# A change to a kernel

A Trainium2 kernel in Tile. Each change is traced through the code before it is run; then its result is given, and at the end why.

## The inputs

From the reference program:

~~~python
kernel_name = 'mk_macaron_d1_jaxref_r8_0da64a'
_drawn_inputs = setup_inputs
def setup_inputs(seed: int=0):
    np.random.seed(seed)
    _w = jnp.asarray
    def _L0_attn_setup():
        import jax, jax.numpy as jnp
        import numpy as np
        BATCH, SEQ, D_EMBED, N_HEADS, D_HEAD = (1, 256, 128, 16, 64)
        MASK_VAL = 10000000000.0
        key = jax.random.key(seed)
        ks = jax.random.split(key, 5)
        s = 1.0 / np.sqrt(D_EMBED).astype(np.float32)
        return {'x': jax.random.normal(ks[0], (BATCH, SEQ, D_EMBED), jnp.float32), 'W_Q': jax.random.normal(ks[1], (N_HEADS, D_HEAD, D_EMBED), jnp.float32) * s, 'W_K': jax.random.normal(ks[2], (N_HEADS, D_HEAD, D_EMBED), jnp.float32) * s, 'W_V': jax.random.normal(ks[3], (N_HEADS, D_HEAD, D_EMBED), jnp.float32) * s, 'W_O': jax.random.normal(ks[4], (N_HEADS, D_EMBED, D_HEAD), jnp.float32) * s}
    _L0_attn_in = _L0_attn_setup()
    def _L0_ffn_setup():
        import jax, jax.numpy as jnp
        import numpy as np
        NEG_INF = jnp.float32(-1000000000.0)
        def _router(x, Wr, br, top_k=2):
            logits = jnp.einsum('bsd,de->bse', x, Wr) + br
            _, top_idx = jax.lax.top_k(logits, top_k)
            num_experts = logits.shape[-1]
            mask = jnp.any(top_idx[..., None] == jnp.arange(num_experts), axis=-2)
            sparse_logits = jnp.where(mask, logits, NEG_INF)
            weights = jax.nn.softmax(sparse_logits, axis=-1)
            return (weights, top_idx, mask)
        key = jax.random.key(seed)
        ks = jax.random.split(key, 8)
        B, S, D, E, H = (4, 256, 128, 8, 512)
        sd = 1.0 / np.sqrt(D)
        sh = 1.0 / np.sqrt(H)
        x = jax.random.normal(ks[0], (B, S, D), dtype=jnp.float32)
        Wr = jax.random.normal(ks[1], (D, E), dtype=jnp.float32) * sd
        br = jnp.zeros((E,), dtype=jnp.float32)
        W1 = jax.random.normal(ks[2], (E, D, H), dtype=jnp.float32) * sd
        b1 = jnp.zeros((E, H), dtype=jnp.float32)
        W2 = jax.random.normal(ks[3], (E, H, D), dtype=jnp.float32) * sh
        b2 = jnp.zeros((E, D), dtype=jnp.float32)
        return {'x': x, 'Wr': Wr, 'br': br, 'W1': W1, 'b1': b1, 'W2': W2, 'b2': b2}
    _L0_ffn_in = _L0_ffn_setup()
    _d = {'L0_attn_x': _L0_attn_in['x'], 'L0_attn_W_Q': _L0_attn_in['W_Q'], 'L0_attn_W_K': _L0_attn_in['W_K'], 'L0_attn_W_V': _L0_attn_in['W_V'], 'L0_attn_W_O': _L0_attn_in['W_O'], 'L0_ffn_Wr': _L0_ffn_in['Wr'], 'L0_ffn_br': _L0_ffn_in['br'], 'L0_ffn_W1': _L0_ffn_in['W1'], 'L0_ffn_b1': _L0_ffn_in['b1'], 'L0_ffn_W2': _L0_ffn_in['W2'], 'L0_ffn_b2': _L0_ffn_in['b2']}
    _x0 = _d['L0_attn_x']
    _d['L0_attn_x'] = jax.random.normal(jax.random.fold_in(jax.random.key(seed), 1), (8, 512, 128), dtype=_x0.dtype)
    del _x0
    return _d
def setup_inputs(seed=0):
    import zlib
    import numpy as np
    out = dict(_drawn_inputs(seed))
    spreads = {'L0_ffn_br': (0.0, 0.1), 'L0_ffn_b1': (0.0, 0.1), 'L0_ffn_b2': (0.0, 0.1)}
    factors = {}
    for name, (base, spread) in spreads.items():
        noise = np.random.default_rng([zlib.crc32(name.encode()), seed]).standard_normal(out[name].shape)
        drawn = base * np.exp(spread * noise) if base else spread * noise
        out[name] = jnp.asarray(drawn.astype(out[name].dtype))
    for name, factor in factors.items():
        out[name] = (out[name] * factor).astype(out[name].dtype)
    return out
~~~

## The kernel

This version passes the check below. Parts that the changes do not touch are left out, as marked.

~~~python
from contextlib import ExitStack, nullcontext
import concourse.bass as bass
import concourse.tile as tile
from concourse import bass_isa, mybir
from concourse._compat import with_exitstack
F32 = mybir.dt.float32
F16 = mybir.dt.float16
BF = mybir.dt.bfloat16
I32 = mybir.dt.int32
AF = mybir.ActivationFunctionType
ALU = mybir.AluOpType
AX = mybir.AxisListType
PSUM = bass.MemoryType.PSUM
DRAM = bass.MemoryType.DRAM
NB, SEQ, D = 8, 512, 128
NH, DH = 16, 64
NE, HID = 8, 512
TS = SEQ // 128
WCOLS = 4 * HID
EPS = 1e-5
NEG = -1e9
PSC = 2.0 ** 14
PAIRS = ((0, 0), (1, 0), (0, 1))
FIRST, LAST = 0, NB - 1
FFN1 = [[1, 2], [3, 4, 5, 6, 7]]
FFN2 = [[0, 1, 2], [3, 4], [5, 6]]
ROOM = {"a": [[1, 2], [0, 1, 2], [5, 6]], "b": [[3, 4, 5, 6, 7], [3, 4]]}
AHEAD = 4
def drain(steps):
    for _ in steps:
        pass
class Kernel:
    def __init__(self, ctx, tc, a):
        self.ctx, self.tc, self.nc, self.a = ctx, tc, tc.nc, a
        self.groups = 0
        self.wdma = []
        self.pool_gate = None
    def pool(self, name, bufs, **kw):
        return self.ctx.enter_context(self.tc.tile_pool(name=name, bufs=bufs, **kw))
    def constants(self):
        nc = self.nc
        c = self.pool("const", 1)
        self.c = c
        self.zero = c.tile([128, 2 * D], F16, name="zero")
        nc.vector.memset(self.zero, 0.0)
        maskf = c.tile([128, 128], F32, name="maskf")
# ... lines 47 to 51 left out
        self.mask = c.tile([128, 512], BF, name="mask")
        nc.vector.memset(self.mask, 0.0)
        nc.vector.tensor_copy(self.mask[:, 384:], maskf)
        low = c.tile([128, 128], F32, name="low")
# ... lines 56 to 60 left out
        self.lowb = c.tile([128, 128], BF, name="lowb")
        nc.vector.tensor_copy(self.lowb, low)
        self.onesb = c.tile([128, 128], BF, name="onesb")
        nc.vector.memset(self.onesb, 1.0)
        self.center = c.tile([128, 128], F32, name="center")
        nc.gpsimd.memset(self.center, -1.0 / D)
        nc.gpsimd.affine_select(
            out=self.center, in_=self.center, pattern=[[-1, 128]], compare_op=ALU.not_equal,
            fill=1.0 - 1.0 / D, base=0, channel_multiplier=1,
        )
        self.onesp = c.tile([1, 128], F32, name="onesp")
        nc.vector.memset(self.onesp, 1.0 / D)
        self.r8 = c.tile([128, NE], F32, name="r8")
        for e in range(NE):
            nc.vector.memset(self.r8[:, e : e + 1], float(NE - e))
        self.tri = c.tile([128, NE, NE], F32, name="tri")
        nc.vector.memset(self.tri, 0.0)
        self.tri128 = c.tile([128, NE, NE], F32, name="tri128")
# ... lines 79 to 83 left out
        ji = c.tile([24, 64], I32, name="ji")
        nc.gpsimd.iota(ji, pattern=[[1, 64]], base=0, channel_multiplier=0)
        self.jf = c.tile([24, 64], F32, name="jf")
        nc.vector.tensor_copy(self.jf, ji)
        pi = c.tile([24, 1], I32, name="pi")
        nc.gpsimd.iota(pi, pattern=[[0, 1]], base=0, channel_multiplier=1)
        self.later = c.tile([24, 2], F32, name="later")
# ... lines 91 to 95 left out
        self.pf = c.tile([24, 1], F32, name="pf")
        nc.vector.tensor_copy(self.pf, pi)
        self.one_hot = c.tile([3 * NE, NE], BF, name="one_hot")
        nc.vector.tensor_scalar(self.one_hot, self.jf[:, 0:NE], self.pf, None, ALU.is_equal)
        self.pick = c.tile([3 * NE, NE], BF, name="pick")
        nc.vector.tensor_scalar(
            self.pick, self.jf[:, 0:NE], self.pf, 1.0 / D, ALU.is_equal, ALU.mult
        )
    def warm_up(self):
        ps = self.mtile([128, 2 * D], "ps_0")
        for _ in range(20):
            self.nc.tensor.matmul(ps, lhsT=self.zero[:, 0:D], rhs=self.zero, start=True, stop=True)
    def pools(self):
        self.small = self.pool("small", 4)
        self.mid = self.pool("mid", 2)
        self.xp = self.pool("x", 5)
        self.rowp = self.pool("rows", 7)
        self.pm = self.pool("pm", 2, space=PSUM)
        self.psS = self.pool("psS", 2, space=PSUM)
        self.psH = self.pool("psH", 1, space=PSUM)
        self.psZ = self.pool("psZ", 2, space=PSUM)
        self.pyf = self.pool("pyf", 1, space=PSUM)
# ... lines 118 to 122 left out
        self.by = self.pool("by", 2)
# ... lines 124 to 126 left out
        self.x2d = self.dram.tile([NB, 128, TS, D], F32, name="x2d")
        self.A = self.c.tile([128, 2, NH, D], F16, name="A")
        self.wv = self.c.tile([128, 2, NH * DH], F16, name="wvs")
        self.wo = self.c.tile([128, 2, 8, D], F16, name="wos")
        self.room = {
            k: self.dram.tile([max(8 * len(p) + NE - 1 for p in v) * 128, 2 * D], F16, name="xs" + k)
            for k, v in ROOM.items()
        }
    def mtile(self, shape, name):
        return self.pm.tile(shape, F32, name=name, tag="m")
    def rtile(self, shape, name):
        if self.wide:
            return self.mtile(shape, name)
        return self.psH.tile(shape, F32, name=name, tag="h")
    def all_max(self, cols, name):
        ar = self.c.tile([128, cols.shape[1]], F32, name=name + "ar")
        self.nc.gpsimd.partition_all_reduce(ar, cols, 128, bass_isa.ReduceOp.max)
        return ar
    def powers(self, m, p, r):
        nc = self.nc
        nc.vector.tensor_scalar(m, m, 2.0 ** -100, None, ALU.max)
        nc.vector.tensor_scalar(
            p.bitcast(I32), m.bitcast(I32), 0x7F800000, None, ALU.bitwise_and
        )
        nc.vector.reciprocal(r, p)
    def split(self, hi, lo, w, scale):
        nc = self.nc
        nc.scalar.activation(hi, w, AF.Copy, scale=scale)
        nc.vector.scalar_tensor_tensor(lo, w, scale, hi, ALU.mult, ALU.subtract)
    def load_x(self, b, again=False):
        t = self.xp.tile([128, TS, D], F32, name="x")
        src = self.x2d[b] if again else self.a["x"][b].rearrange("(t p) d -> p t d", p=128)
        self.nc.sync.dma_start(out=t, in_=src)
        self.x[b] = t
    def load_weights(self, st):
        nc, a = self.nc, self.a
        w = {}
        w["wr"] = st.tile([128, NE], F32, name="wr")
        w["br"] = st.tile([1, NE], F32, name="br")
        w["b1"] = st.tile([3 * NE, HID], F32, name="b1")
        w["b2"] = st.tile([3 * NE, D], F32, name="b2")
        nc.sync.dma_start(out=w["wr"], in_=a["Wr"])
        nc.sync.dma_start(out=w["br"], in_=a["br"])
        nc.sync.dma_start(out=w["b1"], in_=a["b1"].unsqueeze(0).to_broadcast([3, NE, HID]))
        nc.sync.dma_start(out=w["b2"], in_=a["b2"].unsqueeze(0).to_broadcast([3, NE, D]))
        w["w1"] = [st.tile([128, 2, HID], F32, name=f"w1{g}", tag=f"w1{g}") for g in range(4)]
        w["w2"] = [st.tile([128, 2, 4, D], F32, name=f"w2{g}") for g in range(4)]
        for g in range(4):
            e = slice(2 * g, 2 * g + 2)
            nc.sync.dma_start(out=w["w1"][g], in_=a["W1"][e].rearrange("e d h -> d e h"))
        self.load_w2(w, 0, 3)
        return w
    def load_w2(self, w, first, last):
        for g in range(first, last):
            self.nc.sync.dma_start(
                out=w["w2"][g],
                in_=self.a["W2"][2 * g : 2 * g + 2].rearrange("e (q p) d -> p e q d", p=128),
            )
    def load_more_weights(self, st, w):
        nc, a = self.nc, self.a
        self.load_w2(w, 3, 4)
        w["wq"] = st.tile([DH, NH, D], F32, name="wq")
        w["wk"] = st.tile([DH, NH, D], F32, name="wk")
        nc.sync.dma_start(out=w["wq"], in_=a["WQ"].rearrange("a h e -> h a e"))
        nc.sync.dma_start(out=w["wk"], in_=a["WK"].rearrange("a h e -> h a e"))
    def load_last_weights(self, st, w):
        nc, a = self.nc, self.a
        w["wv"] = st.tile([128, NH * DH], F32, name="wv", tag="w10")
        w["wo"] = st.tile([128, 8, D], F32, name="wo", tag="w11")
        nc.sync.dma_start(out=w["wv"], in_=a["WV"])
        nc.sync.dma_start(out=w["wo"], in_=a["WO"].rearrange("(g p) e -> p g e", p=128))
    def maximum(self, out, src):
        self.nc.vector.tensor_reduce(out, src, AX.X, ALU.max, apply_absolute_value=True)
    def thirds(self, parts, w):
        nc = self.nc
        for k in range(3):
            nc.scalar.copy(parts, w)
            if k < 2:
                nc.vector.scalar_tensor_tensor(
                    w, parts, self.later[:, k : k + 1], w, ALU.mult, ALU.add
                )
    def bound(self, out, junk, w):
        return self.nc.scalar.activation(junk, w, AF.Abs, accum_out=out).ins
    def router_weights(self, st, w):
        nc, c = self.nc, self.c
        ps = self.mtile([128, NE], "ps_wr")
        nc.tensor.matmul(ps, lhsT=self.center, rhs=w["wr"], start=True, stop=False)
        nc.tensor.matmul(ps, lhsT=self.onesp, rhs=w["br"], start=False, stop=True)
        mx = st.tile([128, 1], F32, name="mxr")
        self.maximum(mx, ps)
        p = c.tile([128, 1], F32, name="p_r")
        s = c.tile([128, 1], F32, name="s_r")
        self.powers(self.all_max(mx, "r"), p, s)
        nc.vector.tensor_scalar(s, s, 2.0 ** 5, None, ALU.mult)
        self.u_r = c.tile([128, 1], F32, name="u_r")
        nc.vector.tensor_scalar(self.u_r, p, 2.0 ** -7, None, ALU.mult)
        self.wr = c.tile([128, 2, NE], F16, name="wrs")
        self.split(self.wr[:, 0, :], self.wr[:, 1, :], ps, s)
    def ffn_weights(self, st, w):
        nc, c = self.nc, self.c
        self.wd = self.dram.tile([NE, 128, WCOLS], F16, name="wd")
        mx = st.tile([128, 9], F32, name="mx")
        nc.vector.memset(mx[:, 4:5], 0.0)
        self.maximum(mx[0:NE, 4:5], w["b1"][0:NE])
        nc.vector.tensor_scalar(mx[0:NE, 4:5], mx[0:NE, 4:5], 1.0 / D, None, ALU.mult)
        b1 = st.tile([3 * NE, HID], BF, name="b1s")
        self.thirds(b1, w["b1"])
        self.b2 = c.tile([3 * NE, D], BF, name="b2s")
        b2 = st.tile([3 * NE, D], BF, name="b2p")
        self.thirds(b2, w["b2"])
        for g in range(4):
            self.maximum(mx[:, g : g + 1], w["w1"][g].rearrange("p e h -> p (e h)"))
        wst = [st.tile([128, 2, WCOLS], F16, name=f"wst{g}") for g in range(4)]
        for g in range(4):
            last_bound = self.bound(
                mx[:, 5 + g : 6 + g], wst[g][:, 0, 1024:2048],
                w["w2"][g].rearrange("p e q d -> p (e q d)"),
            )
        where = [(self.psS, "s"), (self.psS, "s"), (self.psZ, "z"), (self.psZ, "z"),
                 (self.psH, "h"), (self.pyf, "y"), (self.pm, "m"), (self.pm, "m")]
        w1c = []
        for e, (pool, tag) in enumerate(where):
            ps = pool.tile([128, HID], F32, name="ps_w1", tag=tag)
            nc.tensor.matmul(
                ps, lhsT=self.center, rhs=w["w1"][e // 2][:, e % 2, :], start=True, stop=False
            )
            nc.tensor.matmul(
                ps, lhsT=self.pick[:, e : e + 1].to_broadcast([3 * NE, 128]), rhs=b1,
                start=False, stop=True,
            )
            w1c.append(ps)
        s = c.tile([128, 2], F32, name="s_f")
        p = c.tile([128, 2], F32, name="p_f")
        for k, (cols, e) in enumerate((((0, 5), 3), ((5, 9), 12))):
            ar = self.all_max(mx[:, cols[0] : cols[1]], f"f{k}")
            m = st.tile([128, 1], F32, name=f"m{k}")
            nc.vector.tensor_reduce(m, ar, AX.X, ALU.max)
            self.powers(m, p[:, k : k + 1], s[:, k : k + 1])
            nc.vector.tensor_scalar(s[:, k : k + 1], s[:, k : k + 1], 2.0 ** e, None, ALU.mult)
            if k == 0:
                for e in range(NE):
                    we = wst[e // 2][:, e % 2]
                    with self.behind(last_bound if e >= 3 else None):
                        self.split(we[:, 0:512], we[:, 512:1024], w1c[e], s[:, 0:1])
        self.u_y = c.tile([128, 1], F32, name="u_y")
        nc.vector.tensor_scalar(
            self.u_y, p[:, 0:1], 2.0 ** -18, p[:, 1:2], ALU.mult, ALU.mult
        )
        s_y = c.tile([128, 1], F32, name="s_y")
        nc.vector.tensor_scalar(s_y, s[:, 0:1], 4.0, s[:, 1:2], ALU.mult, ALU.mult)
        nc.vector.tensor_scalar(self.b2, b2, s_y[0 : 3 * NE, :], None, ALU.mult)
        for g in range(4):
            w2e = w["w2"][g].rearrange("p e q d -> p e (q d)")
            self.split(wst[g][:, :, 1024:1536], wst[g][:, :, 1536:2048], w2e, s[:, 1:2])
            self.last_wd = nc.sync.dma_start(
                out=self.wd[2 * g : 2 * g + 2].rearrange("e p c -> p e c"), in_=wst[g]
            ).ins
        return [wst[e // 2][:, e % 2] for e in range(NE)]
    def attn_weights(self, st, w):
        nc, c = self.nc, self.c
        A = [st.tile([128, 8, D], F32, name="A32", tag=f"w1{2 + g}") for g in range(2)]
        mx = st.tile([128, 6], F32, name="mx2")
        for g in range(4):
            ps = self.mtile([128, 4, D], "ps_a")
            for j in range(4):
                h = 4 * g + j
                nc.tensor.matmul(
                    ps[:, j, :], lhsT=w["wk"][:, h, :], rhs=w["wq"][:, h, :], start=True, stop=True
                )
            nc.scalar.copy(A[g // 2][:, g % 2 * 4 : g % 2 * 4 + 4, :], ps)
        for g in range(4):
            Ag = A[g // 2][:, g % 2 * 4 : g % 2 * 4 + 4]
            self.maximum(mx[:, 2 + g : 3 + g], Ag.rearrange("p h d -> p (h d)"))
        self.maximum(mx[:, 0:1], w["wv"])
        self.maximum(mx[:, 1:2], w["wo"].rearrange("p g e -> p (g e)"))
        ar = self.all_max(mx, "a")
        nc.vector.tensor_reduce(ar[:, 2:3], ar[:, 2:6], AX.X, ALU.max)
        p = c.tile([128, 3], F32, name="p_a")
        r = c.tile([128, 3], F32, name="r_a")
        self.powers(ar[:, 0:3], p, r)
        self.rho = c.tile([128, 1], F32, name="rho")
        nc.vector.tensor_scalar(self.rho, p[:, 2:3], 2.0 ** -10, 1.0, ALU.mult, ALU.max)
        rr = c.tile([128, 1], F32, name="rr")
        nc.vector.reciprocal(rr, self.rho)
        s = c.tile([128, 3], F32, name="s_a")
        nc.vector.tensor_scalar(s[:, 0:1], r[:, 0:1], 2.0 ** 7, rr, ALU.mult, ALU.mult)
        nc.vector.tensor_scalar(s[:, 1:2], r[:, 1:2], 2.0 ** 12, None, ALU.mult)
        nc.vector.tensor_scalar(s[:, 2:3], r[:, 2:3], 2.0 ** 5, None, ALU.mult)
        self.u_a = c.tile([128, 1], F32, name="u_a")
        nc.vector.tensor_scalar(self.u_a, p[:, 2:3], 2.0 ** -8, rr, ALU.mult, ALU.mult)
        nc.vector.tensor_scalar(self.u_a, self.u_a, rr, None, ALU.mult)
        self.u_o = c.tile([128, 1], F32, name="u_o")
        nc.vector.tensor_scalar(
            self.u_o, p[:, 0:1], 2.0 ** -19, p[:, 1:2], ALU.mult, ALU.mult
        )
        self.split(self.wv[:, 0], self.wv[:, 1], w["wv"], s[:, 0:1])
        for g in range(2):
            h = slice(8 * g, 8 * g + 8)
            self.split(self.A[:, 0, h], self.A[:, 1, h], A[g], s[:, 2:3])
        self.split(self.wo[:, 0], self.wo[:, 1], w["wo"], s[:, 1:2])
    def stats(self, seqs, shift):
        nc, g = self.nc, self.nc.gpsimd
        n = TS * len(seqs)
        with self.tc.high_priority(offset=1500) if self.urgent else nullcontext():
            st = self.small.tile([128, n, 6], F32, name=f"bst{n}", bufs=3 if n == TS else 1)
            mv = self.small.tile([128, n, 2], F32, name=f"bmv{n}", bufs=3 if n == TS else 1)
# ... lines 333 to 337 left out
            v, r, t2 = (
                self.small.tile([128, n], F32, name=f"{k}{n}", bufs=3 if n == TS else 1)
# ... lines 340 to 361 left out
    def norm(self, b, st):
        nc, x, g = self.nc, self.x[b], self.nc.gpsimd
        mean, r = st[b]
        with self.tc.high_priority(offset=1500) if self.urgent else nullcontext():
            xn = self.mid.tile([128, TS, D], F32, name="xn")
# ... lines 367 to 377 left out
    def enter(self, piece, i, b, st=None):
        nc = self.nc
        xn = self.norm(b, st or self.stats([b], shift=True))
        rows = self.rowp.tile([128, TS, 2, D], F16, name="rows")
        piece["rows"].append(rows)
        nc.scalar.copy(rows[:, :, 0, :], xn)
        e = nc.vector if self.early else nc.gpsimd
        e.tensor_tensor(rows[:, :, 1, :], xn, rows[:, :, 0, :], ALU.subtract)
        xt = self.mid.tile([128, TS, 2, D], F16, name="xrt", bufs=3)
        self.last_enter = nc.sync.dma_start_transpose(
            xt.rearrange("p t l d -> p (t l) d"), rows.rearrange("p t l d -> p (t l d)")
        ).ins
        piece["xrt", i] = xt
    def logits(self, piece, i, b):
        nc, xt = self.nc, piece["xrt", i]
        ps = self.rtile([128, TS, NE], "ps_r")
        for t in range(TS):
            for k, (wl, xl) in enumerate(((0, 0), (1, 0), (0, 1))):
                nc.tensor.matmul(
                    ps[:, t, :], lhsT=xt[:, t, xl, :], rhs=self.wr[:, wl, :],
                    start=(k == 0), stop=(k == 2),
                )
        nc.vector.tensor_scalar(
            piece["logits"][:, TS * i : TS * i + TS, :], ps, self.u_r, None, ALU.mult
        )
    def open_piece(self, seqs, name):
        T = TS * len(seqs)
        nblk = 2 * T + NE - 1
        lp = self.routep
        piece = {
            "seqs": seqs, "T": T, "nblk": nblk, "rows": [], "name": name,
            "logits": lp.tile([128, T, NE], F32, name="lg" + name),
            "w": lp.tile([128, T, 2], F32, name="w" + name),
            "pos": lp.tile([128, T, 2], I32, name="pos" + name),
            "eid": lp.tile([1, nblk], I32, name="eid" + name),
            "sel": lp.tile([3 * NE, nblk], BF, name="sel" + name),
            "xs": self.room[next(k for k in ROOM if seqs in ROOM[k])][0 : nblk * 128, :],
            "ys": self.dram.tile([nblk * 128, D], F32, name="ys" + name),
        }
        piece["send"], piece["work"] = self.scatter(piece), self.blocks(piece)
        return piece
    def clear(self, k, first, last):
        r = self.room[k][first * 128 : last * 128, :].rearrange("(p r) c -> p r c", p=128)
        self.nc.sync.dma_start(
            out=r, in_=self.zero.unsqueeze(1).to_broadcast([128, last - first, 2 * D])
        )
    def behind(self, ins):
        return nullcontext() if ins is None else self.tc.issue_after(ins)
    def top_two(self, L, T):
# ... lines 427 to 429 left out
        m = [tp.tile([128, T], F32, name=f"tm{k}") for k in range(2)]
        oh = [tp.tile(shape, F32, name=f"oh{k}") for k in range(2)]
        v = tp.tile(shape, F32, name="tv")
        iv = tp.tile([128, T], F32, name="ti")
        src = L
        for k in range(2):
# ... lines 436 to 440 left out
            if k == 0:
                src = tp.tile(shape, F32, name="tl2")
                nc.vector.scalar_tensor_tensor(src, oh[0], -3e38, L, ALU.mult, ALU.add)
        return m, oh, r8
    def shares(self, m, T, out):
        nc, tp = self.nc, self.top
        mm = tp.tile([128, T], F32, name="mm")
        nc.vector.tensor_scalar(mm, m[0], NEG, None, ALU.max)
        ex = tp.tile([128, 3, T], F32, name="ex")
# ... lines 450 to 453 left out
        den = tp.tile([128, T], F32, name="tden")
# ... lines 455 to 460 left out
    def dense(self, b, piece, weights):
        nc, x = self.nc, self.x[b]
        xt = piece["xrt", 0]
        m, oh, _ = self.top_two(piece["logits"], TS)
        w2 = self.top.tile([128, TS, 2], F32, name="w2")
        self.shares(m, TS, w2)
        shape = [128, TS, NE]
        wt = self.top.tile(shape, F32, name="wts")
        for k in range(2):
            wide = w2[:, :, k : k + 1].to_broadcast(shape)
            nc.vector.tensor_tensor(oh[k], oh[k], wide, ALU.mult)
        nc.vector.tensor_tensor(wt, oh[0], oh[1], ALU.add)
        def first(n):
            e, q = divmod(n, 4)
            w = weights(e)
            pool, tag = ((self.psS, "s"), (self.psZ, "z"))[n // 2 % 2]
            hps = pool.tile([128, 512], F32, name="hps", tag=tag)
            for k, (wl, xl) in enumerate(PAIRS):
                nc.tensor.matmul(
                    hps, lhsT=w[:, wl * 512 + q * 128 : wl * 512 + q * 128 + 128],
                    rhs=xt[:, :, xl, :], start=(k == 0), stop=(k == 2),
                )
            h = self.bh.tile([128, 2, 512], F16, name="h")
            nc.scalar.activation(h[:, 0, :], hps, AF.Relu)
            nc.vector.scalar_tensor_tensor(
                h[:, 1, :], hps, 0.0, h[:, 0, :], ALU.max, ALU.subtract
            )
            return h
        count = 4 * NE
        h = {n: first(n) for n in range(2)}
        for n in range(count):
            if n + 2 < count:
                h[n + 2] = first(n + 2)
            e, q = divmod(n, 4)
            w = weights(e)
            if q == 0:
                pool, tag = ((self.pyf, "y"), (self.psH, "h"))[e % 2]
                y = pool.tile([128, TS, D], F32, name="yps", tag=tag)
                nc.tensor.matmul(
                    y, lhsT=self.one_hot[:, e : e + 1].to_broadcast([3 * NE, 128]),
                    rhs=self.b2.unsqueeze(1).to_broadcast([3 * NE, TS, D]),
                    start=True, stop=False,
                )
            for t in range(TS):
                for k, (wl, hl) in enumerate(PAIRS):
                    c = 1024 + wl * 512 + q * 128
                    nc.tensor.matmul(
                        y[:, t, :], lhsT=h[n][:, hl, t * 128 : t * 128 + 128],
                        rhs=w[:, c : c + 128], start=False, stop=(q == 3 and k == 2 and t == TS - 1),
                    )
            del h[n]
            if q == 3:
                for t in range(TS):
                    nc.vector.scalar_tensor_tensor(
                        x[:, t, :], y[:, t, :], wt[:, t, e : e + 1], x[:, t, :],
                        ALU.mult, ALU.add,
                    )
            yield
    def dispatch(self, piece):
        nc, tc = self.nc, self.tc
        T, nblk, L = piece["T"], piece["nblk"], piece["logits"]
        tp = self.top
        shape = [128, T, NE]
        m, oh, r8 = self.top_two(L, T)
        M = tp.tile([128, T + 1, NE], BF, name="tM")
        nc.vector.tensor_tensor(M[:, 0:T, :], oh[0], oh[1], ALU.add)
        nc.vector.memset(M[:, T, :], 0.0)
        yield
        ps = self.rtile([128, T + 1, NE], "ps_k")
        nc.tensor.matmul(ps, lhsT=self.lowb, rhs=M, start=True, stop=False)
        for t in range(T):
            nc.tensor.matmul(
                ps[:, t + 1 :, :], lhsT=self.onesb,
                rhs=M[:, t, :].unsqueeze(1).to_broadcast([128, T - t, NE]),
                start=False, stop=(t == T - 1),
            )
        nb = tp.tile([128, NE], F32, name="nbk")
        nc.vector.tensor_scalar(nb, ps[:, T, :], 1.0 / 128, 63.5 / 128, ALU.mult, ALU.add)
        nc.vector.tensor_scalar(nb, nb, 2.0 ** 23, -(2.0 ** 23), ALU.add, ALU.add)
        tt = tp.tile([128, NE, NE], F32, name="ttri")
        wide = nb.unsqueeze(1).to_broadcast([128, NE, NE])
        nc.vector.tensor_tensor(tt, self.tri128, wide, ALU.mult)
        base = tp.tile([128, NE], F32, name="base")
        nc.vector.tensor_reduce(base, tt, AX.X, ALU.add)
        v = tp.tile(shape, F32, name="tv")
        R = tp.tile(shape, F32, name="tl2")
        nc.vector.tensor_tensor(R, ps[:, 0:T, :], base.unsqueeze(1).to_broadcast(shape), ALU.add)
        pf = tp.tile([128, T, 2], F32, name="pf")
        for k in range(2):
            nc.vector.tensor_tensor(v, oh[k], R, ALU.mult)
            nc.vector.tensor_reduce(pf[:, :, k], v, AX.X, ALU.add)
        nc.vector.tensor_copy(piece["pos"], pf)
        ti = tp.tile([128, NE, NE], F32, name="ttri2")
        nc.vector.tensor_tensor(ti, self.tri, wide, ALU.mult)
        incl = tp.tile([128, NE], F32, name="incl")
        nc.vector.tensor_reduce(incl, ti, AX.X, ALU.add)
        K = 3 * NE
        ge = tp.tile([K, nblk, NE], BF, name="ge")
        nc.vector.tensor_tensor(
            ge, self.jf[:, 0:nblk].unsqueeze(2).to_broadcast([K, nblk, NE]),
            incl[0:K, :].unsqueeze(1).to_broadcast([K, nblk, NE]), ALU.is_ge,
        )
        ef = tp.tile([K, nblk], F32, name="ef")
        nc.vector.tensor_reduce(ef, ge, AX.X, ALU.add)
        nc.vector.tensor_scalar(ef, ef, NE - 1.0, None, ALU.min)
        nc.vector.tensor_copy(piece["eid"], ef[0:1, :])
        nc.vector.tensor_scalar(piece["sel"], ef, self.pf, None, ALU.is_equal)
        self.shares(m, T, piece["w"])
    def scatter(self, piece):
# ... lines 570 to 587 left out
    def fetch(self, piece, j):
# ... lines 589 to 592 left out
        if j % 4 == 0:
            n = min(4, nblk - j)
            xt = self.bx.tile([128, 2, 512], F16, name="xt")
# ... lines 596 to 605 left out
        wt = self.bw.tile([128, WCOLS], F16, name="wt")
        ins = nc.sync.dma_start(
            out=wt, in_=self.wd[bass.ds(e, 1)].rearrange("o p c -> (o p) c")
        )
        self.wdma.append(ins.ins)
        piece["wt", j] = wt
    def hidden(self, piece, j):
# ... lines 613 to 616 left out
        hps = (self.psS if self.wide else self.psH).tile(
# ... lines 618 to 627 left out
        h = self.bh.tile([128, 2, 512], F16, name="h")
# ... lines 629 to 633 left out
    def blocks(self, piece):
# ... lines 635 to 641 left out
        for j in range(nblk):
# ... lines 643 to 645 left out
            if j % 4 == 0:
                yps = self.pyf.tile([128, 4, D], F32, name="yps", tag="y")
# ... lines 648 to 659 left out
            if j % 4 == 3 or j == nblk - 1:
                n, g = j % 4 + 1, j - j % 4
                yo = self.by.tile([128, 4, D], F32, name="yo")
# ... lines 663 to 670 left out
    def combine(self, piece, i, b, t):
        nc, x = self.nc, self.x[b]
        drain(piece["work"])
        g = self.gp.tile([128, 2, D], F32, name="g")
# ... lines 675 to 691 left out
    def finish(self, piece, i, b):
        with self.behind(self.wdma[-1]):
            self.load_x(b, again=True)
        for t in range(TS):
            with self.behind(self.pool_gate):
                self.combine(piece, i, b, t)
            yield
        self.nc.sync.dma_start(
            out=self.a["out"][b].rearrange("(t p) d -> p t d", p=128), in_=self.x[b]
        )
    def attn_pools(self):
        self.ap = self.pool("attn", 2)
        self.vp = self.pool("vp", 2)
        self.zp1 = self.pool("zp1", 1)
        self.yp = self.pool("yp", 4)
        self.pp = self.pool("pp", 3)
        self.hp = self.pool("hp", 2)
        self.tp = self.pool("tp", 3)
    def attn_in(self, b):
        nc = self.nc
        xn = self.norm(b, self.stats([b], shift=False))
        rows = self.mid.tile([128, 2, TS, D], F16, name="arow")
        nc.scalar.copy(rows[:, 0], xn)
        e = nc.vector if self.early else nc.gpsimd
        last = e.tensor_tensor(rows[:, 1], xn, rows[:, 0], ALU.subtract)
        xt = self.ap.tile([128, 2, SEQ], F16, name="axt")
        nc.sync.dma_start_transpose(
            xt.rearrange("p l (t d) -> p (l t) d", d=128), rows.rearrange("p l t d -> p (l t d)")
        )
        return {"b": b, "xt": xt, "last": last.ins}
    def values(self, s, half, t):
        nc, xt = self.nc, s["xt"]
        if t == 0:
            V = self.vp.tile([128, TS, 2, 8, DH + 1], F16, name="V")
# ... lines 726 to 728 left out
        V = s["V", half]
        ps = self.mtile([128, 512], "ps_v")
# ... lines 731 to 736 left out
        ps = ps.rearrange("p (h d) -> p h d", d=DH)
        nc.scalar.copy(V[:, t, 0, :, 0:DH], ps)
        nc.vector.tensor_tensor(V[:, t, 1, :, 0:DH], ps, V[:, t, 0, :, 0:DH], ALU.subtract)
    def project(self, s, h):
        nc, xt = self.nc, s["xt"]
        ps = self.mtile([128, 512], "ps_y")
        for k, (al, xl) in enumerate(PAIRS):
            nc.tensor.matmul(
                ps, lhsT=self.A[:, al, h, :], rhs=xt[:, xl, :], start=(k == 0), stop=(k == 2)
            )
        y = self.yp.tile([128, 2, 512], F16, name="yT")
        self.split(y[:, 0, :], y[:, 1, :], ps, self.u_a)
        s["y", h] = y
    def scores(self, s, hp, n):
        nc, xt = self.nc, s["xt"]
        if n == 0:
            for h in (2 * hp, 2 * hp + 1):
                s["P", h] = self.pp.tile([128, 1280], F32, name="P32")
# ... lines 755 to 758 left out
        ps = self.psS.tile([128, 512], F32, name="ps_s", tag="s")
# ... lines 760 to 767 left out
        for hd, i, off in bank:
            w = 128 * (i + 1)
            o = 64 * i * (i + 1)
            P = s["P", 2 * hp + hd][:, o : o + w]
            nm = self.small.tile([128, 1], F32, name="nm", bufs=8)
# ... lines 773 to 777 left out
    def split_p(self, s, h):
        nc, P = self.nc, s["P", h]
        hl = self.hp.tile([128, 2, 1280], F16, name="Phl")
        nc.scalar.activation(hl[:, 0, :], P, AF.Copy, scale=PSC)
        nc.vector.scalar_tensor_tensor(
            hl[:, 1, :], P, PSC, hl[:, 0, :], ALU.mult, ALU.subtract
        )
        pt = self.tp.tile([128, 2, 10, 128], F16, name="PT")
        nc.sync.dma_start_transpose(
            pt.rearrange("p l g c -> p (l g) c"), hl.rearrange("p l c -> p (l c)")
        )
        s["PT", h] = pt
    def mix(self, s, h):
        nc = self.nc
        PT = s.pop(("PT", h))
        half, j = divmod(h, 8)
        V = s["V", half]
        zp = self.psZ.tile([128, TS, DH + 1], F32, name="zp", tag="z")
# ... lines 796 to 804 left out
        R = self.small.tile([128, TS], F32, name="R")
        nc.vector.reciprocal(R, zp[:, :, DH])
        if j % 2 == 0:
            s["zn"] = self.mid.tile([128, TS, 2, DH], F32, name="zn")
# ... lines 809 to 812 left out
        if j == 0:
            s["zt"] = self.zp1.tile([128, TS, 2, 512], F16, name="zt")
        zt = s["zt"]
        if j % 2 == 1:
            zf = zn.rearrange("p t h d -> p t (h d)")
            c = j // 2 * 128
            zh = zt[:, :, 0, c : c + 128]
            nc.scalar.copy(zh, zf)
            nc.gpsimd.tensor_tensor(zt[:, :, 1, c : c + 128], zf, zh, ALU.subtract)
        if j == 7:
            z = self.ap.tile([128, TS, 8, 128], F16, name="zT")
            for g in range(2):
                nc.sync.dma_start_transpose(
                    z[:, 2 * g : 2 * g + 2].rearrange("p t c d -> p (t c) d"),
                    zt[:, 2 * g : 2 * g + 2].rearrange("p t l d -> p (t l d)"),
                )
            s["zT", half] = z
    def attn_out(self, s, i):
        nc, b = self.nc, s["b"]
        ps = self.mtile([128, D], "ps_o")
        n = 0
        for half in range(2):
            for c in range(4):
                for wl, zl in PAIRS:
                    nc.tensor.matmul(
                        ps, lhsT=s["zT", half][:, i, zl * 4 + c, :],
                        rhs=self.wo[:, wl, half * 4 + c, :],
# ... lines 840 to 843 left out
        nc.vector.scalar_tensor_tensor(
            x[:, i, :], ps, self.u_o, x[:, i, :], ALU.mult, ALU.add
        )
        if i == TS - 1:
            nc.sync.dma_start(out=self.x2d[b], in_=x)
    def run(self):
        nc = self.nc
        self.early = True
        self.wide = True
        self.urgent = True
        self.constants()
        self.pools()
        p1 = [self.open_piece(s, f"a{i}") for i, s in enumerate(FFN1)]
        p2 = [self.open_piece(s, f"b{i}") for i, s in enumerate(FFN2)]
        where1 = {b: (p, i) for p in p1 for i, b in enumerate(p["seqs"])}
        where2 = {b: (p, i) for p in p2 for i, b in enumerate(p["seqs"])}
        where2[LAST] = None
        self.warm_up()
        self.load_x(FIRST)
        logits = self.routep.tile([128, TS, NE], F32, name="lg")
        ends = {"rows": [], "logits": logits}
        with self.tc.tile_pool(name="stage", bufs=1) as st:
            w = self.load_weights(st)
            self.enter(ends, 0, FIRST)
            with self.behind(self.last_norm):
                self.router_weights(st, w)
            with self.behind(self.last_enter):
                self.load_more_weights(st, w)
                for b in (1, 2, 3, 4):
                    self.load_x(b)
            with self.tc.high_priority(offset=5000), self.behind(self.last_norm):
                first = self.ffn_weights(st, w)
            with self.behind(self.last_wd):
                self.load_last_weights(st, w)
            self.logits(ends, 0, FIRST)
            with self.tc.high_priority(offset=3000):
                drain(self.dense(FIRST, ends, lambda e: first[e]))
            self.attn_weights(st, w)
            self.urgent = False
            self.early = False
            for p, k in ((p1[0], "a"), (p1[1], "b")):
                m = self.stats(p["seqs"][0:2], shift=True)
                for i, b in enumerate(p["seqs"]):
                    if i == 2:
                        for later in p["seqs"][2:]:
                            self.load_x(later)
                        m.update(self.stats(p["seqs"][2:], shift=True))
                    self.enter(p, i, b, m)
                    self.logits(p, i, b)
                with self.behind(self.last_enter):
                    self.clear(k, 0, {"a": 31, "b": 47}[k])
                drain(p["send"])
            self.urgent = True
        self.attn_pools()
        seqs = {}
        self.early = True
        seqs[0] = self.attn_in(0)
        self.pool_gate = None
        for t in range(TS):
            self.values(seqs[0], 0, t)
        for h in range(2):
            self.project(seqs[0], h)
        self.early = False
        self.wide = False
        N = NB * 8
        events, paced = [], []
        def at(t, f, *args):
            events.append((t, f, args))
        def pace(gen, units, t0, t1):
            paced.append([gen, units, t0, t1, 0])
        def tick(t):
            events.sort(key=lambda e: e[0])
            while events and events[0][0] <= t:
                _, f, args = events.pop(0)
                f(*args)
            for p in paced:
                gen, units, t0, t1, done = p
                want = min(units, int(units * (t - t0) / (t1 - t0) + 1e-6))
                while p[4] < want:
                    next(gen, None)
                    p[4] += 1
        def begin(b, t):
            if t == 0:
                load(b)
            with self.behind(self.pool_gate):
                self.combine(*where1[b], b, t)
            if t == TS - 1:
                seqs[b] = self.attn_in(b)
                self.pool_gate = seqs[b]["last"]
        def enter(p, i, b):
            with self.behind(self.pool_gate):
                self.enter(p, i, b)
        def load(b):
            with self.behind(self.wdma[-1]):
                self.load_x(b)
        def ffn(p, t0, t1):
            pace(p["work"], 2 * p["nblk"] + 1, t0, t1)
        def send(p, t, t0, t1):
            at(t, next, p["send"])
            pace(p["send"], p["T"] + 1, t0, t1)
        def done(p, t0, t1):
            n = len(p["seqs"])
            for i, b in enumerate(p["seqs"]):
                pace(self.finish(p, i, b), TS + 1, t0 + (t1 - t0) * i / n, t0 + (t1 - t0) * (i + 1) / n)
# ... lines 948 to 1007 left out
        def fetched(e):
            if e not in wts:
                wts[e] = self.bw.tile([128, WCOLS], F16, name="wt")
                with self.behind(self.wdma[-1]):
                    nc.sync.dma_start(out=wts[e], in_=self.wd[e])
            return wts[e]
# ... lines 1014 to 1016 left out
        for _ in self.dense(LAST, ends, fetched):
# ... lines 1018 to 1023 left out
@with_exitstack
def macaron(ctx: ExitStack, tc: tile.TileContext, a):
    Kernel(ctx, tc, a).run()
def kernel(**inputs):
# ... lines 1028 to 1046 left out
    a = {
        k: nc.dram_tensor(k, list(v.shape), mybir.dt.from_np(v.dtype), kind="ExternalInput").ap()
        for k, v in host.items()
    }
    a["out"] = nc.dram_tensor("out", [NB, SEQ, D], F32, kind="ExternalOutput").ap()
# ... lines 1052 to 1057 left out
~~~

## The check

Each version is built for the chip and then run in the instruction-level simulator with its race detector on. The run must end, and the outputs must be finite and agree with the reference within bounds. A version can fail by a data race, a semaphore race, a deadlock, NaN or inf, wrong values, a read of memory that it has not written, or a refusal by the build. The simulator fills memory that was never written with NaN and refuses most reads of bytes that still belong to an earlier tile. Tile gives a tile its slot at its first write; tiles of one tag take their slots in the order in which the code first writes them, while other ready work may be reordered; a deadlock over slots is found when the kernel is built.

## Change 1, to the kernel above

~~~diff
--- before.py
+++ after.py
@@ -1,4 +1,4 @@
-from contextlib import ExitStack, nullcontext
+from contextlib import ExitStack, contextmanager, nullcontext
 import concourse.bass as bass
 import concourse.tile as tile
 from concourse import bass_isa, mybir
@@ -35,6 +35,7 @@
         self.groups = 0
         self.wdma = []
         self.pool_gate = None
+        self.queued = {}
     def pool(self, name, bufs, **kw):
         return self.ctx.enter_context(self.tc.tile_pool(name=name, bufs=bufs, **kw))
     def constants(self):
@@ -174,17 +175,15 @@
         for g in range(4):
             e = slice(2 * g, 2 * g + 2)
             nc.sync.dma_start(out=w["w1"][g], in_=a["W1"][e].rearrange("e d h -> d e h"))
-        self.load_w2(w, 0, 3)
+        self.load_w2(w, 0)
         return w
-    def load_w2(self, w, first, last):
-        for g in range(first, last):
-            self.nc.sync.dma_start(
-                out=w["w2"][g],
-                in_=self.a["W2"][2 * g : 2 * g + 2].rearrange("e (q p) d -> p e q d", p=128),
-            )
+    def load_w2(self, w, g):
+        self.nc.sync.dma_start(
+            out=w["w2"][g],
+            in_=self.a["W2"][2 * g : 2 * g + 2].rearrange("e (q p) d -> p e q d", p=128),
+        )
     def load_more_weights(self, st, w):
         nc, a = self.nc, self.a
-        self.load_w2(w, 3, 4)
         w["wq"] = st.tile([DH, NH, D], F32, name="wq")
         w["wk"] = st.tile([DH, NH, D], F32, name="wk")
         nc.sync.dma_start(out=w["wq"], in_=a["WQ"].rearrange("a h e -> h a e"))
@@ -197,55 +196,59 @@
         nc.sync.dma_start(out=w["wo"], in_=a["WO"].rearrange("(g p) e -> p g e", p=128))
     def maximum(self, out, src):
         self.nc.vector.tensor_reduce(out, src, AX.X, ALU.max, apply_absolute_value=True)
-    def thirds(self, parts, w):
+    def third(self, k, parts, w):
         nc = self.nc
-        for k in range(3):
-            nc.scalar.copy(parts, w)
-            if k < 2:
-                nc.vector.scalar_tensor_tensor(
-                    w, parts, self.later[:, k : k + 1], w, ALU.mult, ALU.add
-                )
+        nc.scalar.copy(parts, w)
+        if k < 2:
+            nc.vector.scalar_tensor_tensor(
+                w, parts, self.later[:, k : k + 1], w, ALU.mult, ALU.add
+            )
     def bound(self, out, junk, w):
         return self.nc.scalar.activation(junk, w, AF.Abs, accum_out=out).ins
-    def router_weights(self, st, w):
-        nc, c = self.nc, self.c
-        ps = self.mtile([128, NE], "ps_wr")
-        nc.tensor.matmul(ps, lhsT=self.center, rhs=w["wr"], start=True, stop=False)
-        nc.tensor.matmul(ps, lhsT=self.onesp, rhs=w["br"], start=False, stop=True)
-        mx = st.tile([128, 1], F32, name="mxr")
-        self.maximum(mx, ps)
-        p = c.tile([128, 1], F32, name="p_r")
-        s = c.tile([128, 1], F32, name="s_r")
-        self.powers(self.all_max(mx, "r"), p, s)
-        nc.vector.tensor_scalar(s, s, 2.0 ** 5, None, ALU.mult)
-        self.u_r = c.tile([128, 1], F32, name="u_r")
-        nc.vector.tensor_scalar(self.u_r, p, 2.0 ** -7, None, ALU.mult)
-        self.wr = c.tile([128, 2, NE], F16, name="wrs")
-        self.split(self.wr[:, 0, :], self.wr[:, 1, :], ps, s)
-    def ffn_weights(self, st, w):
+    def scale(self, cols, name, lift, p, s):
+        nc = self.nc
+        ar = self.all_max(cols, name)
+        m = self.c.tile([128, 1], F32, name=name + "m")
+        nc.vector.tensor_reduce(m, ar, AX.X, ALU.max)
+        self.powers(m, p, s)
+        nc.vector.tensor_scalar(s, s, lift, None, ALU.mult)
+    def weights(self, st, w, ends):
         nc, c = self.nc, self.c
         self.wd = self.dram.tile([NE, 128, WCOLS], F16, name="wd")
+        wst = [st.tile([128, 2, WCOLS], F16, name=f"wst{g}") for g in range(4)]
         mx = st.tile([128, 9], F32, name="mx")
+        mxr = st.tile([128, 1], F32, name="mxr")
+        s = c.tile([128, 3], F32, name="s_f")
+        p = c.tile([128, 3], F32, name="p_f")
+        b1 = st.tile([3 * NE, HID], BF, name="b1s")
+        self.b2 = c.tile([3 * NE, D], BF, name="b2s")
+        b2 = st.tile([3 * NE, D], BF, name="b2p")
+        self.wr = c.tile([128, 2, NE], F16, name="wrs")
+        self.u_r = c.tile([128, 1], F32, name="u_r")
         nc.vector.memset(mx[:, 4:5], 0.0)
         self.maximum(mx[0:NE, 4:5], w["b1"][0:NE])
+        self.third(0, b1, w["b1"])
+        self.enter(ends, 0, FIRST)
+        for g in range(1, 4):
+            self.load_w2(w, g)
         nc.vector.tensor_scalar(mx[0:NE, 4:5], mx[0:NE, 4:5], 1.0 / D, None, ALU.mult)
-        b1 = st.tile([3 * NE, HID], BF, name="b1s")
-        self.thirds(b1, w["b1"])
-        self.b2 = c.tile([3 * NE, D], BF, name="b2s")
-        b2 = st.tile([3 * NE, D], BF, name="b2p")
-        self.thirds(b2, w["b2"])
-        for g in range(4):
+        ps_r = self.mtile([128, NE], "ps_wr")
+        nc.tensor.matmul(ps_r, lhsT=self.center, rhs=w["wr"], start=True, stop=False)
+        nc.tensor.matmul(ps_r, lhsT=self.onesp, rhs=w["br"], start=False, stop=True)
+        self.third(1, b1, w["b1"])
+        self.third(2, b1, w["b1"])
+        def w1_bound(g):
             self.maximum(mx[:, g : g + 1], w["w1"][g].rearrange("p e h -> p (e h)"))
-        wst = [st.tile([128, 2, WCOLS], F16, name=f"wst{g}") for g in range(4)]
-        for g in range(4):
-            last_bound = self.bound(
+        def w2_bound(g):
+            self.bound(
                 mx[:, 5 + g : 6 + g], wst[g][:, 0, 1024:2048],
                 w["w2"][g].rearrange("p e q d -> p (e q d)"),
             )
         where = [(self.psS, "s"), (self.psS, "s"), (self.psZ, "z"), (self.psZ, "z"),
-                 (self.psH, "h"), (self.pyf, "y"), (self.pm, "m"), (self.pm, "m")]
+                 (self.psH, "h"), (self.pyf, "y"), (self.pm, "m"), (self.psZ, "z")]
         w1c = []
-        for e, (pool, tag) in enumerate(where):
+        def center(e):
+            pool, tag = where[e]
             ps = pool.tile([128, HID], F32, name="ps_w1", tag=tag)
             nc.tensor.matmul(
                 ps, lhsT=self.center, rhs=w["w1"][e // 2][:, e % 2, :], start=True, stop=False
@@ -255,19 +258,44 @@
                 start=False, stop=True,
             )
             w1c.append(ps)
-        s = c.tile([128, 2], F32, name="s_f")
-        p = c.tile([128, 2], F32, name="p_f")
-        for k, (cols, e) in enumerate((((0, 5), 3), ((5, 9), 12))):
-            ar = self.all_max(mx[:, cols[0] : cols[1]], f"f{k}")
-            m = st.tile([128, 1], F32, name=f"m{k}")
-            nc.vector.tensor_reduce(m, ar, AX.X, ALU.max)
-            self.powers(m, p[:, k : k + 1], s[:, k : k + 1])
-            nc.vector.tensor_scalar(s[:, k : k + 1], s[:, k : k + 1], 2.0 ** e, None, ALU.mult)
-            if k == 0:
-                for e in range(NE):
-                    we = wst[e // 2][:, e % 2]
-                    with self.behind(last_bound if e >= 3 else None):
-                        self.split(we[:, 0:512], we[:, 512:1024], w1c[e], s[:, 0:1])
+        def w1_split(e):
+            we = wst[e // 2][:, e % 2]
+            self.split(we[:, 0:512], we[:, 512:1024], w1c[e], s[:, 0:1])
+        def w2_split(e):
+            we = wst[e // 2][:, e % 2]
+            self.split(
+                we[:, 1024:1536], we[:, 1536:2048],
+                w["w2"][e // 2][:, e % 2].rearrange("p q d -> p (q d)"), s[:, 1:2],
+            )
+            if e % 2 == 1:
+                g = e // 2
+                self.last_wd = nc.sync.dma_start(
+                    out=self.wd[2 * g : 2 * g + 2].rearrange("e p c -> p e c"), in_=wst[g]
+                ).ins
+        w1_bound(0)
+        self.maximum(mxr, ps_r)
+        self.scale(mxr, "r", 2.0 ** 5, p[:, 2:3], s[:, 2:3])
+        self.split(self.wr[:, 0, :], self.wr[:, 1, :], ps_r, s[:, 2:3])
+        nc.vector.tensor_scalar(self.u_r, p[:, 2:3], 2.0 ** -7, None, ALU.mult)
+        for e in range(7):
+            center(e)
+            if e % 2 == 1:
+                w1_bound(e // 2 + 1)
+        for k in range(3):
+            self.third(k, b2, w["b2"])
+        self.scale(mx[:, 0:5], "f0", 2.0 ** 3, p[:, 0:1], s[:, 0:1])
+        w2_bound(0)
+        w2_bound(1)
+        self.logits(ends, 0, FIRST)
+        for e in range(3):
+            w1_split(e)
+        center(7)
+        w2_bound(2)
+        w1_split(3)
+        w2_bound(3)
+        self.scale(mx[:, 5:9], "f1", 2.0 ** 12, p[:, 1:2], s[:, 1:2])
+        for e in range(4, 8):
+            w1_split(e)
         self.u_y = c.tile([128, 1], F32, name="u_y")
         nc.vector.tensor_scalar(
             self.u_y, p[:, 0:1], 2.0 ** -18, p[:, 1:2], ALU.mult, ALU.mult
@@ -275,13 +303,8 @@
         s_y = c.tile([128, 1], F32, name="s_y")
         nc.vector.tensor_scalar(s_y, s[:, 0:1], 4.0, s[:, 1:2], ALU.mult, ALU.mult)
         nc.vector.tensor_scalar(self.b2, b2, s_y[0 : 3 * NE, :], None, ALU.mult)
-        for g in range(4):
-            w2e = w["w2"][g].rearrange("p e q d -> p e (q d)")
-            self.split(wst[g][:, :, 1024:1536], wst[g][:, :, 1536:2048], w2e, s[:, 1:2])
-            self.last_wd = nc.sync.dma_start(
-                out=self.wd[2 * g : 2 * g + 2].rearrange("e p c -> p e c"), in_=wst[g]
-            ).ins
-        return [wst[e // 2][:, e % 2] for e in range(NE)]
+        w2_split(0)
+        return [wst[e // 2][:, e % 2] for e in range(NE)], w2_split
     def attn_weights(self, st, w):
         nc, c = self.nc, self.c
         A = [st.tile([128, 8, D], F32, name="A32", tag=f"w1{2 + g}") for g in range(2)]
@@ -516,6 +539,24 @@
                         ALU.mult, ALU.add,
                     )
             yield
+    @contextmanager
+    def in_order(self):
+        traced = self.nc.cur_bb.bb.instructions
+        last = traced[-1]
+        yield
+        assert traced is self.nc.cur_bb.bb.instructions
+        start = next(k for k in reversed(range(len(traced))) if traced[k] is last) + 1
+        for i in traced[start:]:
+            before = self.queued.get(i.engine)
+            if before is not None:
+                self.tc.add_manual_dep(
+                    i, before.name,
+                    mybir.DependencyInfo(
+                        mybir.DependencyClass.NoSync, mybir.DependencyReason.DATA
+                    ),
+                    reason="in_order",
+                )
+            self.queued[i.engine] = i
     def dispatch(self, piece):
         nc, tc = self.nc, self.tc
         T, nblk, L = piece["T"], piece["nblk"], piece["logits"]
@@ -858,26 +899,24 @@
         where1 = {b: (p, i) for p in p1 for i, b in enumerate(p["seqs"])}
         where2 = {b: (p, i) for p in p2 for i, b in enumerate(p["seqs"])}
         where2[LAST] = None
-        self.warm_up()
-        self.load_x(FIRST)
         logits = self.routep.tile([128, TS, NE], F32, name="lg")
         ends = {"rows": [], "logits": logits}
         with self.tc.tile_pool(name="stage", bufs=1) as st:
-            w = self.load_weights(st)
-            self.enter(ends, 0, FIRST)
-            with self.behind(self.last_norm):
-                self.router_weights(st, w)
-            with self.behind(self.last_enter):
+            with self.in_order():
+                self.warm_up()
+                self.load_x(FIRST)
+                w = self.load_weights(st)
+                first, w2_split = self.weights(st, w, ends)
                 self.load_more_weights(st, w)
                 for b in (1, 2, 3, 4):
                     self.load_x(b)
-            with self.tc.high_priority(offset=5000), self.behind(self.last_norm):
-                first = self.ffn_weights(st, w)
+                e = 1
+                for n, _ in enumerate(self.dense(FIRST, ends, lambda e: first[e])):
+                    if n % 2 == 0 and e < NE:
+                        w2_split(e)
+                        e += 1
             with self.behind(self.last_wd):
                 self.load_last_weights(st, w)
-            self.logits(ends, 0, FIRST)
-            with self.tc.high_priority(offset=3000):
-                drain(self.dense(FIRST, ends, lambda e: first[e]))
             self.attn_weights(st, w)
             self.urgent = False
             self.early = False
~~~

### Trace

1. Hunks in order.
 - Import of `contextmanager`; `self.queued = {}` in `__init__`.
 - `load_w2(w, g)` loads one group; `load_weights` issues group 0 only, and `load_more_weights` no longer issues group 3.
 - `thirds` becomes `third(k, ...)`. `router_weights` and `ffn_weights` merge into `weights`, with a new helper `scale`. `s_f` and `p_f` grow to [128,3]; `rm`, `f0m`, `f1m` go into pool `c`.
 - `where[7]` moves from tag `m` to tag `z`; centering, bounds and splits become closures called in a new order; `self.logits` moves inside.
 - W2 splitting goes per expert (`w2_split(e)`), with the `wd` store at odd `e`.
 - New `in_order`, which chains instructions per engine with NoSync edges.
 - `run` puts warm-up, loads, `weights` and `dense` inside `in_order`, and calls `w2_split(1..7)` between trips of `dense`.

2. Names. Only `router_weights`, `ffn_weights` and `run` called the removed functions in the printed code. `load_w2` has callers with g = 0 in `load_weights` and `for g in range(1, 4)` in `weights`, so all four `w2` tiles are loaded, each before its `w2_bound(g)`. `self.enter(ends, 0, FIRST)` needs `self.x[0]`, set by `load_x(FIRST)` earlier in `run`. The local `center(e)` does not hide the tile, which is read as `self.center`. `self.last_wd` is set by `w2_split` for odd `e`. Names resolve.

3. Do the maxima cover every column of `mx` that `scale` reads? `w1_bound(0)` comes first; the loop `for e in range(7)` calls `w1_bound(e // 2 + 1)` at e = 1, 3, 5, giving 1, 2, 3. Column 4 has a memset over 128 partitions and then the maximum and the 1/D product on partitions 0–7. So columns 0–4 exist before `self.scale(mx[:, 0:5], "f0", ...)`. Columns 5–8 come from `w2_bound(0..3)`, all above `self.scale(mx[:, 5:9], "f1", ...)`. `mxr` is written over 128 partitions from `ps_r` before its scale. No column is read unwritten.

4. Do the thirds still read the right values? `self.maximum(mx[0:NE, 4:5], w["b1"][0:NE])` precedes `self.third(0, b1, w["b1"])`, which alters `w["b1"]`. Thirds 1 and 2 precede the first `center(0)`, which reads `b1`. Each call copies, then subtracts when k < 2, the same sequence as the old loop. `b2` gets its three calls in one loop before `tensor_scalar(self.b2, b2, s_y...)`. Same arithmetic.

5. Scales. Lifts are 2^5 for the router, 2^3 for W1 and 2^12 for W2, equal to the old `2.0 ** e` with e = 3 and 12. For the router, the new `tensor_reduce` reduces a [128,1] tile, giving itself. Column slices such as `s[:, 2:3]` are [128,1] fp32 operands, the form that `s[:, 0:1]` already had. `u_r` and `self.wr` are written before `self.logits`, which reads both. The values agree with the old ones.

6. PSUM slots, because an in-order chain can turn a backward need into a deadlock. Tag `m` has two slots: `ps_0` takes one and `ps_wr` the second. `center(6)` is the third and needs `ps_0`, whose only accessors are the earlier warm-up matmuls. `logits` takes the fourth, `ps_r`, and needs `ps_wr`, whose readers (`maximum` and `split` into `self.wr`) are traced earlier. The logits tile is released by its own `tensor_scalar`, traced at once. Tag `s` holds experts 0 and 1, `h` holds 4, `y` holds 5. Tag `z` holds 2 and 3, then `center(7)` needs the slot of expert 2; `for e in range(3): w1_split(e)` is traced just above it. Every wait points to earlier-traced work.

7. What if the old `where[7] = m` had been kept: `ps_r`, experts 6 and 7 would compete for two slots. The move to `z` takes expert 7 out of tag `m`, and `center(7)` still precedes `w1_split(7)`, so `w1c[7]` exists, being appended eighth.

8. Can the engine chains in `dense` cross? Before it, all eight `w1_split` calls are traced, so tags s, z, h, y are free. PE order is `first(0)`, `first(1)`, `first(2)`, y for n = 0, and so on. `first(2)` and `first(3)` take tag z. `first(4)`, at trip n = 2, needs the slot of hps 0, read by h[0]'s two writes, traced earlier. The write of h[n+2] on ScalarE and VectorE may wait for the release of h[n-k] by PE's y matmuls; those lie at or before trip n, and PE never needs h[n+2] to reach them. The y bank of expert e+2 needs the x updates of expert e, traced four trips before. At n = 31 no `first` is left. The size of pool `bh` is in left-out lines, but the argument holds for two or more slots. No cycle forms.

9. Does each W2 half exist before `dense` reads it? Expert 0 is split at `w2_split(0)`, before `dense`. After the yields at n = 0, 2, 4, 6, 8, 10, 12 come experts 1 to 7. Expert e's columns 1024 on are read first at n = 4e: 4, 8, ..., 28. Expert 1 is traced after trip 0 and read at trip 4; expert 7 after trip 12 and read at 28. `first(n)` reads columns 0 to 1023 only, all split in `weights`. Thus Tile sees write before read each time.

10. Junk from `bound`: it writes `wst[g][:, 0, 1024:2048]`, 1024 fp16 values for the 2·4·128 inputs. Does it destroy a finished split? All four bounds are traced before `w2_split(0)`, and W1 splits touch columns below 1024. The `wd` stores are issued at e = 1, 3, 5, 7, after both halves of the group. Each group is complete before its store.

11. DMA queue on SP. The chain puts `x[0]` and weights first, then `enter`'s transpose, `w2[1..3]`, `wq`, `wk`, and x for 1 to 4. Pool `x` has five slots for sequences 0–4, so none waits on a later release. The transpose waits on `norm` (partly left out), which needs `x[0]`. The stores of `wd` follow with waits on the splits, traced earlier. `load_last_weights` reuses tags `w10` and `w11`; their readers are bounds and centers already traced, and `last_wd` is the store for g = 3. It closes.

12. `in_order` itself: `traced[-1]` exists because `constants` emitted instructions. The edge runs from `before` to the later `i` on one engine, always along trace order, so edges plus data dependencies are acyclic; NoSync removes no semaphore. That the instruction list is a stable object is a builder matter not shown; the assert and the identity search depend on it. The dropped `behind` and `high_priority` were ordering only; Tile still makes the semaphores from accesses.

13. Space: `stage` loses `m0` and `m1`; `c` gains three one-column tiles and loses `s_r` and `p_r`. Growth is negligible.

14. Weighing: no fault is established. The riskiest new access is `dense` reading W2 columns of an expert split lazily, closed by `if n % 2 == 0 and e < NE: w2_split(e)`, which keeps ahead of n = 4e. The remaining risk is a slot cycle under the chain or the builder's handling of the list. The forecast is a pass.

Verdict before the run: it passes the check (chance of passing: 87 in 100).

### Result

The version passed the check.

## Why change 1 passed

A near version deadlocked:

~~~text
DeadlockException: Deadlock detected!
Tile ps_r_383 (needed by I-384, InstMatmult from kernel.py::418) is waiting for a slot of tag 'm' of pool 'pm' (bufs=2); all of that tag's slots are held by ps_w1_362, ps_w1_365.
Tile xrt_1466 (needed by I-1467, InstDmaTransposeAnt from kernel.py::409) is waiting for a slot of tag 'xrt' (without tag= or offset=, a tile's tag is its name) of pool 'mid' (bufs=3); all of that tag's slots are held by xrt_1263, xrt_1285, xrt_316.
If the tiles on a line above must be live at the same time, raise bufs= for their tag or give some of them another tag.
  line 1090, in kernel: with tile.TileContext(nc, schedule_with_timeline_sim=True) as tc:
~~~

From that version to this one:

~~~diff
--- before.py
+++ after.py
@@ -246,5 +246,5 @@
             )
         where = [(self.psS, "s"), (self.psS, "s"), (self.psZ, "z"), (self.psZ, "z"),
-                 (self.psH, "h"), (self.pyf, "y"), (self.pm, "m"), (self.pm, "m")]
+                 (self.psH, "h"), (self.pyf, "y"), (self.pm, "m"), (self.psZ, "z")]
         w1c = []
         def center(e):
@@ -278,7 +278,7 @@
         self.split(self.wr[:, 0, :], self.wr[:, 1, :], ps_r, s[:, 2:3])
         nc.vector.tensor_scalar(self.u_r, p[:, 2:3], 2.0 ** -7, None, ALU.mult)
-        for e in range(8):
+        for e in range(7):
             center(e)
-            if e % 2 == 1 and e < 7:
+            if e % 2 == 1:
                 w1_bound(e // 2 + 1)
         for k in range(3):
@@ -290,4 +290,5 @@
         for e in range(3):
             w1_split(e)
+        center(7)
         w2_bound(2)
         w1_split(3)
~~~

Tag `m` of `pm` has two slots. The change also uses `in_order`, whose NoSync edges keep each engine in traced order. A tile that waits on work traced later, behind it on some engine, therefore closes a cycle.

The tightest place is `self.logits(ends, 0, FIRST)`, because `rtile` takes an `m` slot while `self.wide` is true. Here `center(6)` holds one `m` slot. The other was `ps_wr`'s, and its readers are traced before the logits. Expert 7 sits in `(self.psZ, "z")`, and `center(7)` follows the `w1_split(e)` loop that frees expert 2's `z` slot.

The near version put experts 6 and 7 both in `pm` and centered all eight before the logits. The message matches: `ps_r_383` waits while `ps_w1_362, ps_w1_365` hold both slots. Their release needs `w1_split(6)` and `w1_split(7)`, which VectorE must run after the logits' `tensor_scalar`, which needs `ps_r`. The `xrt` line is likely a consequence, with `xrt_316` held by the stuck logits.

The kernel before the change also gave both experts `pm`. There `self.logits` was traced after `ffn_weights`, so the splits came first, and no chain bound the engines. The deciding rule comes from the code and the message.

On a chip. No chip run of this version is shown, and a pass in the simulator leaves that open.

The trace in hindsight. The forecast was right. Step 6 decided it by following tag `m` through `ps_0`, `ps_wr`, `center(6)` and `ps_r`, and tag `z` to `center(7)`. Step 7 named the near version's fault: "`ps_r`, experts 6 and 7 would compete for two slots".

Step 8 is false in "traced four trips before": expert e's x updates come at trip 4e+3 and the y tile of e+2 at trip 4e+8, five trips later. The conclusion stands. Step 2 lists `router_weights` among the callers of the removed functions, but its printed body calls none of them; the names still resolve.

Steps 8 and 11 touched left-out lines (the size of `bh`, part of `norm`), and step 12 left the stability of the instruction list open. The pass settles that the build found no slot cycle and accepted `in_order`.

To carry over. When a change chains each engine's instructions in traced order, list for every pool tag the tiles in first-write order, and check that each reused slot's last accessor is traced before the tile that takes it.
